# A change to a kernel

A Trainium2 kernel in Tile. Each change is traced through the code before it is run; then its result is given, and at the end why.

## The inputs

From the reference program:

~~~python
kernel_name = 'mk_conv_preact_d2_conv_nhwc32_825e79'
~~~

The reference program's inputs, by name, type and shape:

~~~text
x: float32 [16, 256, 32, 32]
L0_conv_pos_embedding: float32 [1, 1024, 256]
L0_conv_w_qkv: float32 [256, 384]
L0_conv_w_out: float32 [128, 256]
L0_conv_b_out: float32 [256]
L0_conv_w_ff1: float32 [256, 128]
L0_conv_b_ff1: float32 [128]
L0_conv_w_ff2: float32 [128, 256]
L0_conv_b_ff2: float32 [256]
L0_conv_g1: float32 [256]
L0_conv_beta1: float32 [256]
L0_conv_g2: float32 [256]
L0_conv_beta2: float32 [256]
L1_conv_rel_h: float32 [1, 256, 1, 32]
L1_conv_rel_w: float32 [1, 256, 32, 1]
L1_conv_gate_w: float32 [256, 256, 3]
L1_conv_gate_b: float32 [256]
L1_conv_in_proj_w: float32 [1024, 256]
L1_conv_conv_w: float32 [512, 1, 4]
L1_conv_conv_b: float32 [512]
L1_conv_x_proj_w: float32 [144, 512]
L1_conv_dt_proj_w: float32 [512, 16]
L1_conv_dt_proj_b: float32 [512]
L1_conv_A_log: float32 [512, 64]
L1_conv_D: float32 [512]
L1_conv_out_proj_w: float32 [256, 512]
~~~

## The kernel

This version passes the check below.

~~~python
from contextlib import ExitStack
from itertools import chain
import concourse.bass as bass
import concourse.tile as tile
from concourse import mybir
from concourse._compat import with_exitstack
from concourse.bass import ds, ts
from concourse.masks import make_identity
F32 = mybir.dt.float32
AF = mybir.ActivationFunctionType
ALU = mybir.AluOpType
AX = mybir.AxisListType
PSUM = bass.MemoryType.PSUM
DRAM = bass.MemoryType.DRAM
P = 128
C = 256
KC = C // P
L = 1024
HL = 512
NG = 16
HEADS, DH = 4, 32
INNER = HEADS * DH
NJ = L // P
DI = 512
ND = DI // P
NS = 64
RANK = 16
CONV = 4
_COLS = {}
_n = 0
for _name, _w in (
    ("b_out", KC), ("b_ff2", KC), ("g1", KC), ("beta1", KC), ("g2", KC), ("beta2", KC),
    ("b_ff1", 1), ("conv_b", ND), ("dt_b", ND), ("D", ND),
    ("conv_w", ND * CONV), ("rel_h", KC * 32), ("rel_w", KC * 32), ("A_log", ND * NS),
):
    _COLS[_name] = (_n, _w)
    _n += _w
NV = _n
@with_exitstack
def attention_then_scan_kernel(
    ctx: ExitStack,
    tc: tile.TileContext,
    x: bass.AP,
    pos: bass.AP,
    w_qk: bass.AP,
    w_v: bass.AP,
    w_out: bass.AP,
    w_ff1: bass.AP,
    w_ff2: bass.AP,
    w_gate: bass.AP,
    w_in: bass.AP,
    w_x: bass.AP,
    w_dt: bass.AP,
    w_o: bass.AP,
    gate_bias: bass.AP,
    vecs: bass.AP,
    out: bass.AP,
):
    nc = tc.nc
    B = x.shape[0]
    def pool(name, bufs, **kw):
        return ctx.enter_context(tc.tile_pool(name=name, bufs=bufs, **kw))
    const = pool("const", 1)
    xres = pool("xres", 2)
    xpads = pool("xpads", 2)
    wide = pool("wide", 10)
    upool = pool("upool", 2 * ND)
    dtp = pool("dtp", 1)
    dels = pool("dels", 2)
    half = pool("half", 4)
    ptp = pool("ptp", 3)
    small = pool("small", 2)
    scan = pool("scan", 2)
    bcd = pool("bcd", 2, space=DRAM)
    mm = pool("mm", 3, space=PSUM)
    accp = pool("accp", 1, space=PSUM)
    yps = pool("yps", 1, space=PSUM)
    vec = const.tile([P, NV], F32, name="vec")
    nc.sync.dma_start(vec, vecs)
    def col(name, i=0, n=1):
        o, w = _COLS[name]
        assert i + n <= w
        return vec[:, o + i : o + i + n]
    def weight(name, src, k):
        t = const.tile([P, k, src.shape[-1]], F32, name=name)
        nc.sync.dma_start(t, src.rearrange("(k p) e -> p k e", p=P))
        return t
    wqk_s = weight("wqk_s", w_qk, KC)
    wv_s = weight("wv_s", w_v, KC)
    wout_s = weight("wout_s", w_out, 1)
    wff1_s = weight("wff1_s", w_ff1, KC)
    wff2_s = weight("wff2_s", w_ff2, 1)
    win_s = weight("win_s", w_in, KC)
    wx_s = weight("wx_s", w_x, ND)
    wo_s = weight("wo_s", w_o, ND)
    wg_s = const.tile([P, KC, 3, C], F32, name="wg_s")
    nc.sync.dma_start(wg_s, w_gate.rearrange("(k p) t o -> p k t o", p=P))
    wdt_s = const.tile([RANK, DI], F32, name="wdt_s")
    nc.sync.dma_start(wdt_s, w_dt)
    gate_b = const.tile([P, HL], F32, name="gate_b")
    for q in range(2):
        nc.sync.dma_start(gate_b[:, ts(q, C)], gate_bias.partition_broadcast(P))
    ident = const.tile([P, P], F32, name="ident")
    make_identity(nc, ident)
    avg = const.tile([P, P], F32, name="avg")
    nc.vector.memset(avg, 1.0 / C)
    eps = const.tile([P, 1], F32, name="eps")
    nc.vector.memset(eps, 1e-5)
    a_neg = const.tile([P, ND * NS], F32, name="a_neg")
    nc.scalar.activation(a_neg, col("A_log", 0, ND * NS), AF.Exp)
    nc.vector.tensor_scalar(a_neg, a_neg, -1.0, None, ALU.mult)
    def psum(name, dims=P):
        return mm.tile([P, HL], F32, name=name, tag="mm")[:dims]
    def work(name, n=L):
        return wide.tile([P, L + 2 + CONV], F32, name=name, tag="wide")[:, :n]
    def hwork(name):
        return half.tile([P, HL], F32, name=name, tag="half")
    def hs(h):
        return ts(h, HL)
    def grouped(ap):
        return ap.rearrange("p (h g t) -> p h g t", g=NG, t=2)
    def over_group(s):
        return s.unsqueeze(1).unsqueeze(3).to_broadcast([P, L // (2 * NG), NG, 2])
    def group_norm(src, dst):
        def mean_of(parts, name):
            s = small.tile([P, KC, NG], F32, name=f"{name}_s", tag=f"{name}_s")
            for k in range(KC):
                view = parts[k].rearrange("p (h g t) -> p g h t", g=NG, t=2)
                nc.vector.tensor_reduce(s[:, k, :], view, AX.XY, ALU.add)
            m = psum(f"{name}_ps")[:, :NG]
            for k in range(KC):
                nc.tensor.matmul(m, avg, s[:, k, :], start=(k == 0), stop=(k == KC - 1))
            return m
        per = C / (C * L / NG)
        m = mean_of(src, "gn_m")
        mean = small.tile([P, NG], F32, name="gn_mean", tag="gn_mean")
        nc.vector.tensor_scalar(mean, m, per, None, ALU.mult)
        yield
        sq = []
        for k in range(KC):
            nc.vector.tensor_tensor(
                grouped(dst[k]), grouped(src[k]), over_group(mean), ALU.subtract
            )
            q = work("gn_sq")
            nc.scalar.activation(q, dst[k], AF.Square)
            sq.append(q)
            yield
        v = mean_of(sq, "gn_v")
        rstd = small.tile([P, NG], F32, name="gn_rstd", tag="gn_rstd")
        nc.scalar.activation(rstd, v, AF.Ln, bias=eps, scale=per)
        nc.scalar.activation(rstd, rstd, AF.Exp, scale=-0.5)
        yield
        for k in range(KC):
            nc.vector.tensor_tensor(
                grouped(dst[k]), grouped(dst[k]), over_group(rstd), ALU.mult
            )
            yield
    def layer_norm(src, dst, g, b):
        for h in range(2):
            m = psum("ln_m")
            for k in range(KC):
                nc.tensor.matmul(m, avg, src[k][:, hs(h)], start=(k == 0), stop=(k == KC - 1))
            v = psum("ln_v")
            for k in range(KC):
                d = dst[k][:, hs(h)]
                nc.vector.tensor_tensor(d, src[k][:, hs(h)], m, ALU.subtract)
                q = hwork("ln_sq")
                nc.scalar.activation(q, d, AF.Square)
                nc.tensor.matmul(v, avg, q, start=(k == 0), stop=(k == KC - 1))
            r = hwork("ln_r")
            nc.scalar.activation(r, v, AF.Ln, bias=eps)
            nc.scalar.activation(r, r, AF.Exp, scale=-0.5)
            yield
            for k in range(KC):
                d = dst[k][:, hs(h)]
                nc.vector.scalar_tensor_tensor(d, d, col(g, k), r, ALU.mult, ALU.mult)
                nc.vector.tensor_scalar(d, d, col(b, k), None, ALU.add)
            yield
    state = [dict() for _ in range(B)]
    def attention_layer(b):
        X = xres.tile([P, KC, L], F32, name="X", tag="X")
        state[b]["X"] = X
        nc.gpsimd.dma_start(X, x[b].rearrange("(k p) l -> p k l", p=P))
        tok = []
        for k in range(KC):
            t = work("tok")
            nc.gpsimd.dma_start(t, pos[ts(k, P), :])
            tok.append(t)
        yield
        xs = [X[:, k, :] for k in range(KC)]
        gn = [work("gn") for _ in range(KC)]
        yield from group_norm(xs, gn)
        for k in range(KC):
            nc.vector.tensor_tensor(tok[k], tok[k], gn[k], ALU.add)
        yield
        xn = [work("xn") for _ in range(KC)]
        yield from layer_norm(tok, xn, "g1", "beta1")
        vv = []
        for g in range(2):
            t = work("vv").rearrange("p (j h e) -> p j h e", j=NJ // 2, h=HEADS)
            nc.gpsimd.memset(t[:, :, :, DH:], 1.0)
            ps = psum("v_ps").rearrange("p (j e) -> p j e", j=NJ // 2)
            for j in range(NJ // 2):
                for k in range(KC):
                    nc.tensor.matmul(
                        ps[:, j, :], xn[k][:, ts(g * (NJ // 2) + j, P)], wv_s[:, k, :],
                        start=(k == 0), stop=(k == KC - 1),
                    )
            nc.scalar.copy(t[:, :, :, :DH], ps.rearrange("p j (h d) -> p j h d", h=HEADS))
            vv.append(t)
            yield
        def query_key(h):
            qa, ka = work("qa"), work("ka")
            for hf in range(2):
                ps = psum("qk_ps", 2 * DH)
                for k in range(KC):
                    nc.tensor.matmul(
                        ps, wqk_s[:, k, ts(h, 2 * DH)], xn[k][:, hs(hf)],
                        start=(k == 0), stop=(k == KC - 1),
                    )
                nc.scalar.activation(qa[:DH, hs(hf)], ps[:DH], AF.Copy, scale=DH**-0.5)
                nc.scalar.copy(ka[:DH, hs(hf)], ps[DH:])
            nc.gpsimd.memset(ka[DH : DH + 1], 1.0)
            return qa, ka
        ao = sums = None
        for h in range(HEADS):
            qa, ka = query_key(h)
            yield
            mx = small.tile([P, NJ, 2], F32, name="mx", tag="mx")
            for c in range(NJ):
                for hf in range(2):
                    s = psum("s_ps")
                    nc.tensor.matmul(
                        s, qa[:DH, ts(c, P)], ka[:DH, hs(hf)], start=True, stop=True
                    )
                    nc.vector.tensor_reduce(mx[:, c, hf : hf + 1], s, AX.X, ALU.max)
                yield
            neg = small.tile([P, NJ], F32, name="neg", tag="neg")
            nc.vector.tensor_reduce(neg, mx, AX.X, ALU.max, negate=True)
            for hf in range(2):
                row = psum("row_ps", 1)
                for c in range(NJ // 2):
                    i = hf * (NJ // 2) + c
                    nc.tensor.matmul(
                        row[:, ts(c, P)], neg[:, i : i + 1], ident, start=True, stop=True
                    )
                nc.scalar.copy(qa[DH : DH + 1, hs(hf)], row)
            yield
            if h == 0:
                ao, sums = work("ao"), work("sums")
            for hf in range(2):
                av = accp.tile([P, HL], F32, name="av", tag="av")[: 2 * DH]
                for j in range(NJ):
                    s = psum("st_ps")
                    nc.tensor.matmul(
                        s, ka[: DH + 1, ts(j, P)], qa[: DH + 1, hs(hf)], start=True, stop=True
                    )
                    pt = ptp.tile([P, HL], F32, name="pt", tag="pt")
                    nc.scalar.activation(pt, s, AF.Exp)
                    nc.tensor.matmul(
                        av, vv[j // (NJ // 2)][:, j % (NJ // 2), h, :], pt,
                        start=(j == 0), stop=(j == NJ - 1),
                    )
                    if j % 2:
                        yield
                nc.scalar.copy(ao[ts(h, DH), hs(hf)], av[:DH])
                nc.scalar.copy(sums[ts(h, DH), hs(hf)], av[DH:])
            yield
        for hf in range(2):
            nc.vector.reciprocal(sums[:, hs(hf)], sums[:, hs(hf)])
            nc.vector.tensor_tensor(ao[:, hs(hf)], ao[:, hs(hf)], sums[:, hs(hf)], ALU.mult)
            for k in range(KC):
                ps = psum("o_ps")
                nc.tensor.matmul(ps, wout_s[:, 0, ts(k, P)], ao[:, hs(hf)], start=True, stop=True)
                t = tok[k][:, hs(hf)]
                nc.vector.scalar_tensor_tensor(t, ps, col("b_out", k), t, ALU.add, ALU.add)
            yield
        xn = [work("xn2") for _ in range(KC)]
        yield from layer_norm(tok, xn, "g2", "beta2")
        for k in range(KC):
            nc.gpsimd.tensor_tensor(xs[k], xs[k], tok[k], ALU.add)
        hdn = work("hdn")
        for hf in range(2):
            ps = psum("f1_ps")
            for k in range(KC):
                nc.tensor.matmul(
                    ps, wff1_s[:, k, :], xn[k][:, hs(hf)], start=(k == 0), stop=(k == KC - 1)
                )
            nc.scalar.activation(hdn[:, hs(hf)], ps, AF.Gelu, bias=col("b_ff1"))
        for hf in range(2):
            for k in range(KC):
                ps = psum("f2_ps")
                nc.tensor.matmul(ps, wff2_s[:, 0, ts(k, P)], hdn[:, hs(hf)], start=True, stop=True)
                t = xs[k][:, hs(hf)]
                nc.vector.scalar_tensor_tensor(t, ps, col("b_ff2", k), t, ALU.add, ALU.add)
            yield
    def scan_inputs(b):
        X = state[b]["X"]
        xp = xpads.tile([P, KC, L + 2], F32, name="xp", tag="xp")
        state[b]["xp"] = xp
        nc.gpsimd.memset(xp[:, :, 0:1], 0.0)
        nc.gpsimd.memset(xp[:, :, L + 1 : L + 2], 0.0)
        body = [xp[:, k, 1 : L + 1] for k in range(KC)]
        yield from group_norm([X[:, k, :] for k in range(KC)], body)
        for k in range(KC):
            v = body[k].rearrange("p (i j) -> p i j", j=32)
            rh = col("rel_h", 32 * k, 32).unsqueeze(1).to_broadcast([P, 32, 32])
            rw = col("rel_w", 32 * k, 32).unsqueeze(2).to_broadcast([P, 32, 32])
            nc.vector.tensor_tensor(v, v, rh, ALU.add)
            nc.vector.tensor_tensor(v, v, rw, ALU.add)
            yield
        us = []
        for d in range(ND):
            up = work("up", L + CONV - 1)
            nc.gpsimd.memset(up[:, : CONV - 1], 0.0)
            u = upool.tile([P, L], F32, name="u", tag="u")
            last = d * CONV + CONV - 1
            for hf in range(2):
                ps = psum("u_ps")
                for k in range(KC):
                    nc.tensor.matmul(
                        ps, win_s[:, k, ts(d, P)], body[k][:, hs(hf)],
                        start=(k == 0), stop=(k == KC - 1),
                    )
                nc.scalar.copy(up[:, ds(CONV - 1 + hf * HL, HL)], ps)
                nc.scalar.activation(
                    u[:, hs(hf)], ps, AF.Identity,
                    bias=col("conv_b", d), scale=col("conv_w", last),
                )
            yield
            for t in range(CONV - 1):
                nc.vector.scalar_tensor_tensor(
                    u, up[:, t : t + L], col("conv_w", d * CONV + t), u, ALU.mult, ALU.add
                )
            us.append(u)
            yield
        for u in us:
            nc.scalar.activation(u, u, AF.Silu)
        yield
        dt = dtp.tile([RANK, L], F32, name="dt", tag="dt")
        bc = work("bc")
        for hf in range(2):
            for dst, lo, n in ((dt, 0, RANK), (bc, RANK, 2 * NS)):
                ps = psum("x_ps", n)
                for d in range(ND):
                    nc.tensor.matmul(
                        ps, wx_s[:, d, lo : lo + n], us[d][:, hs(hf)],
                        start=(d == 0), stop=(d == ND - 1),
                    )
                nc.scalar.copy(dst[:, hs(hf)], ps)
            yield
        rows = bcd.tile([2 * NS, L], F32, name="rows", tag="rows")
        nc.gpsimd.dma_start(rows, bc)
        state[b].update(us=us, dt=dt, rows=rows)
        yield
    def deltas(b, d):
        delta = dels.tile([P, L], F32, name="delta", tag="delta", bufs=2)
        for hf in range(2):
            ps = psum("d_ps")
            nc.tensor.matmul(
                ps, wdt_s[:, ts(d, P)], state[b]["dt"][:, hs(hf)], start=True, stop=True
            )
            o = delta[:, hs(hf)]
            e, s, l = hwork("sp_e"), hwork("sp_s"), hwork("sp_l")
            nc.scalar.activation(e, ps, AF.Abs, bias=col("dt_b", d))
            nc.scalar.activation(e, e, AF.Exp, scale=-1.0)
            nc.vector.tensor_scalar(s, e, 1.0, None, ALU.add)
            nc.scalar.activation(l, s, AF.Ln)
            nc.vector.scalar_tensor_tensor(e, s, 1.0, e, ALU.subtract, ALU.subtract)
            nc.vector.tensor_tensor(l, l, e, ALU.subtract)
            nc.scalar.activation(o, ps, AF.Relu, bias=col("dt_b", d))
            nc.vector.tensor_tensor(o, o, l, ALU.add)
        du = dels.tile([P, L], F32, name="du", tag="du", bufs=2)
        nc.vector.tensor_tensor(du, delta, state[b]["us"][d], ALU.mult)
        return delta, du
    def scan_layer(b, side):
        us, rows = state[b]["us"], state[b]["rows"]
        for pair in range(ND // 2):
            blocks = (2 * pair, 2 * pair + 1)
            dd = [deltas(b, d) for d in blocks]
            ys = [yps.tile([P, L], F32, name="y", tag=f"y{i}") for i in range(2)]
            for n in range(NS):
                bt = scan.tile([P, L], F32, name="bt", tag="bt")
                ct = scan.tile([P, L], F32, name="ct", tag="ct")
                nc.sync.dma_start(bt, rows[n : n + 1].partition_broadcast(P))
                nc.sync.dma_start(ct, rows[NS + n : NS + n + 1].partition_broadcast(P))
                for i, d in enumerate(blocks):
                    delta, du = dd[i]
                    da = scan.tile([P, L], F32, name="da", tag="da")
                    at = d * NS + n
                    nc.scalar.activation(da, delta, AF.Exp, scale=a_neg[:, at : at + 1])
                    hh = scan.tile([P, L], F32, name="hh", tag="hh")
                    nc.vector.tensor_tensor(hh, du, bt, ALU.mult)
                    nc.vector.tensor_tensor_scan(hh, da, hh, 0.0, ALU.mult, ALU.add)
                    nc.vector.tensor_tensor(hh, hh, ct, ALU.mult)
                    for hf in range(2):
                        nc.tensor.matmul(
                            ys[i][:, hs(hf)], ident, hh[:, hs(hf)],
                            start=(n == 0), stop=(n == NS - 1),
                        )
                next(side, None)
            for i, d in enumerate(blocks):
                for hf in range(2):
                    u = us[d][:, hs(hf)]
                    nc.vector.scalar_tensor_tensor(
                        u, u, col("D", d), ys[i][:, hs(hf)], ALU.mult, ALU.add
                    )
            for d in blocks:
                for hf in range(2):
                    ps = psum("z_ps")
                    for k in range(KC):
                        nc.tensor.matmul(
                            ps, win_s[:, k, ds(DI + d * P, P)],
                            state[b]["xp"][:, k, ds(1 + hf * HL, HL)],
                            start=(k == 0), stop=(k == KC - 1),
                        )
                    z = hwork("z")
                    nc.scalar.activation(z, ps, AF.Silu)
                    u = us[d][:, hs(hf)]
                    nc.vector.tensor_tensor(u, u, z, ALU.mult)
    def gate_and_store(b):
        st = state[b]
        for o in range(KC):
            for hf in range(2):
                ps = psum("g_ps")
                for q in range(2):
                    first = o * HL + hf * 2 + q
                    for i in range(3 * KC):
                        k, t = divmod(i, 3)
                        nc.tensor.matmul(
                            ps[:, ts(q, C)], st["xp"][:, k, ds(first + t, P, 4)], wg_s[:, k, t, :],
                            start=(i == 0), stop=(i == 3 * KC - 1),
                        )
                g = hwork("g")
                nc.vector.tensor_tensor(g, ps, gate_b, ALU.add)
                nc.scalar.activation(g, g, AF.Sigmoid)
                ps = psum("m_ps")
                for q in range(2):
                    first = o * HL + hf * 2 + q
                    for d in range(ND):
                        nc.tensor.matmul(
                            ps[:, ts(q, C)], st["us"][d][:, ds(first, P, 4)], wo_s[:, d, :],
                            start=(d == 0), stop=(d == ND - 1),
                        )
                nc.vector.tensor_tensor(g, g, ps, ALU.mult)
                t = st["X"][:, o, hs(hf)]
                nc.gpsimd.tensor_tensor(t, t, g, ALU.add)
                yield
            nc.gpsimd.dma_start(out[b, ts(o, P), :], st["X"][:, o, :])
        st.clear()
    def prepare(b):
        return chain(attention_layer(b), scan_inputs(b))
    for _ in prepare(0):
        pass
    for b in range(B):
        parts = []
        if b > 0:
            parts.append(gate_and_store(b - 1))
        if b + 1 < B:
            parts.append(prepare(b + 1))
        side = chain(*parts)
        scan_layer(b, side)
        for _ in side:
            pass
    for _ in gate_and_store(B - 1):
        pass
def kernel(**inputs):
    import numpy as np
    import concourse.bacc as bacc
    from concourse.bass_utils import run_bass_kernel_spmd
    a0 = {k[8:]: np.asarray(v) for k, v in inputs.items() if k.startswith("L0_conv_")}
    a1 = {k[8:]: np.asarray(v) for k, v in inputs.items() if k.startswith("L1_conv_")}
    x = np.asarray(inputs["x"])
    B = x.shape[0]
    def by_part(v, k):
        return v.reshape(k, P, -1).transpose(1, 0, 2).reshape(P, -1)
    qkv = a0["w_qkv"].reshape(C, 3, HEADS, DH)
    parts = {
        "b_out": by_part(a0["b_out"], KC), "b_ff2": by_part(a0["b_ff2"], KC),
        "g1": by_part(a0["g1"], KC), "beta1": by_part(a0["beta1"], KC),
        "g2": by_part(a0["g2"], KC), "beta2": by_part(a0["beta2"], KC),
        "b_ff1": by_part(a0["b_ff1"], 1),
        "conv_b": by_part(a1["conv_b"], ND), "dt_b": by_part(a1["dt_proj_b"], ND),
        "D": by_part(a1["D"], ND), "conv_w": by_part(a1["conv_w"], ND),
        "rel_h": by_part(a1["rel_h"], KC), "rel_w": by_part(a1["rel_w"], KC),
        "A_log": by_part(a1["A_log"], ND),
    }
    arrays = {
        "x": x.reshape(B, C, L),
        "pos": a0["pos_embedding"][0].T,
        "w_qk": qkv[:, :2].transpose(0, 2, 1, 3).reshape(C, 2 * INNER),
        "w_v": qkv[:, 2].reshape(C, INNER),
        "w_out": a0["w_out"],
        "w_ff1": a0["w_ff1"],
        "w_ff2": a0["w_ff2"],
        "w_gate": a1["gate_w"].transpose(1, 2, 0),
        "w_in": a1["in_proj_w"].T,
        "w_x": a1["x_proj_w"].T,
        "w_dt": a1["dt_proj_w"].T,
        "w_o": a1["out_proj_w"].T,
        "gate_bias": a1["gate_b"][None],
        "vecs": np.concatenate([parts[n] for n in _COLS], axis=1),
    }
    arrays = {f"in_{k}_dram": np.ascontiguousarray(v) for k, v in arrays.items()}
    nc = bacc.Bacc("TRN2", target_bir_lowering=False, num_devices=1)
    args = [
        nc.dram_tensor(k, v.shape, mybir.dt.from_np(v.dtype), kind="ExternalInput").ap()
        for k, v in arrays.items()
    ]
    args.append(nc.dram_tensor("out_0_dram", (B, C, L), F32, kind="ExternalOutput").ap())
    with tile.TileContext(nc) as tc:
        attention_then_scan_kernel(tc, *args)
    r = run_bass_kernel_spmd(nc, [arrays], core_ids=[0])
    return r.results[0]["out_0_dram"].reshape(x.shape)
~~~

## The check

Each version is built for the chip and then run in the instruction-level simulator with its race detector on. The run must end, and the outputs must be finite and agree with the reference within bounds. A version can fail by a data race, a semaphore race, a deadlock, NaN or inf, wrong values, a read of memory that it has not written, or a refusal by the build. The simulator fills memory that was never written with NaN and refuses most reads of bytes that still belong to an earlier tile. Tile gives a tile its slot at its first write; tiles of one tag take their slots in the order in which the code first writes them, while other ready work may be reordered; a deadlock over slots is found when the kernel is built. The race detector takes semaphore waits and drains, with what follows from them, as order. Queue order serves between TensorE's matmuls and transposes, except in the row-tile case below; on another engine it does not order a compute instruction's write after an earlier compute instruction's read, whatever the distance. It also counts as data races, when nothing orders them, two engines on one PSUM bank and 32-partition quadrant, reads included; two matmuls from different row tiles of one tiling mode into one bank and quadrant; and two Pool instructions in which different Q7 cores both read or both write the same 16 partitions, the cores being counted from each operand's start partition. A wait on an engine's compute instruction covers its earlier compute instructions. Most reads of SBUF or PSUM bytes last written under another tensor's name are refused, padding included.

## Change 1, to the kernel above

~~~diff
--- before.py
+++ after.py
@@ -63,7 +63,7 @@
     const = pool("const", 1)
     xres = pool("xres", 2)
     xpads = pool("xpads", 2)
-    wide = pool("wide", 10)
+    wide = pool("wide", 9)
     upool = pool("upool", 2 * ND)
     dtp = pool("dtp", 1)
     dels = pool("dels", 2)
@@ -102,6 +102,13 @@
         nc.sync.dma_start(gate_b[:, ts(q, C)], gate_bias.partition_broadcast(P))
     ident = const.tile([P, P], F32, name="ident")
     make_identity(nc, ident)
+    fold = const.tile([P, 2, P], F32, name="fold")
+    nc.vector.memset(fold, 0.0)
+    for i in range(2):
+        for j in range(2):
+            nc.vector.tensor_copy(
+                fold[ts(j, 64), i, ts(i, 64)], ident[ts(j, 64), ts(j, 64)]
+            )
     avg = const.tile([P, P], F32, name="avg")
     nc.vector.memset(avg, 1.0 / C)
     eps = const.tile([P, 1], F32, name="eps")
@@ -209,62 +216,78 @@
             nc.scalar.copy(t[:, :, :, :DH], ps.rearrange("p j (h d) -> p j h d", h=HEADS))
             vv.append(t)
             yield
-        def query_key(h):
+        def query_key(pair):
             qa, ka = work("qa"), work("ka")
             for hf in range(2):
-                ps = psum("qk_ps", 2 * DH)
+                ps = psum("qk_ps")
                 for k in range(KC):
                     nc.tensor.matmul(
-                        ps, wqk_s[:, k, ts(h, 2 * DH)], xn[k][:, hs(hf)],
+                        ps, wqk_s[:, k, ts(pair, P)], xn[k][:, hs(hf)],
                         start=(k == 0), stop=(k == KC - 1),
                     )
-                nc.scalar.activation(qa[:DH, hs(hf)], ps[:DH], AF.Copy, scale=DH**-0.5)
-                nc.scalar.copy(ka[:DH, hs(hf)], ps[DH:])
-            nc.gpsimd.memset(ka[DH : DH + 1], 1.0)
+                for e in range(2):
+                    o = 2 * DH * e
+                    nc.scalar.activation(
+                        qa[o : o + DH, hs(hf)], ps[o : o + DH], AF.Copy, scale=DH**-0.5
+                    )
+                    nc.scalar.copy(ka[o : o + DH, hs(hf)], ps[o + DH : o + 2 * DH])
+            for e in range(2):
+                nc.gpsimd.memset(ka[2 * DH * e + DH : 2 * DH * e + DH + 1], 1.0)
             return qa, ka
         ao = sums = None
-        for h in range(HEADS):
-            qa, ka = query_key(h)
-            yield
-            mx = small.tile([P, NJ, 2], F32, name="mx", tag="mx")
+        for pair in range(HEADS // 2):
+            qa, ka = query_key(pair)
+            yield
+            mx = small.tile([P, 2, NJ, 2], F32, name="mx", tag="mx")
             for c in range(NJ):
                 for hf in range(2):
-                    s = psum("s_ps")
-                    nc.tensor.matmul(
-                        s, qa[:DH, ts(c, P)], ka[:DH, hs(hf)], start=True, stop=True
-                    )
-                    nc.vector.tensor_reduce(mx[:, c, hf : hf + 1], s, AX.X, ALU.max)
-                yield
-            neg = small.tile([P, NJ], F32, name="neg", tag="neg")
+                    for e in range(2):
+                        r = ds(2 * DH * e, DH)
+                        s = psum("s_ps")
+                        nc.tensor.matmul(
+                            s, qa[r, ts(c, P)], ka[r, hs(hf)], start=True, stop=True
+                        )
+                        nc.vector.tensor_reduce(mx[:, e, c, hf : hf + 1], s, AX.X, ALU.max)
+                    yield
+            neg = small.tile([P, 2, NJ], F32, name="neg", tag="neg")
             nc.vector.tensor_reduce(neg, mx, AX.X, ALU.max, negate=True)
-            for hf in range(2):
-                row = psum("row_ps", 1)
-                for c in range(NJ // 2):
-                    i = hf * (NJ // 2) + c
-                    nc.tensor.matmul(
-                        row[:, ts(c, P)], neg[:, i : i + 1], ident, start=True, stop=True
-                    )
-                nc.scalar.copy(qa[DH : DH + 1, hs(hf)], row)
-            yield
-            if h == 0:
+            for e in range(2):
+                o = 2 * DH * e + DH
+                for hf in range(2):
+                    row = psum("row_ps", 1)
+                    for c in range(NJ // 2):
+                        i = hf * (NJ // 2) + c
+                        nc.tensor.matmul(
+                            row[:, ts(c, P)], neg[:, e, i : i + 1], ident, start=True, stop=True
+                        )
+                    nc.scalar.copy(qa[o : o + 1, hs(hf)], row)
+            yield
+            if pair == 0:
                 ao, sums = work("ao"), work("sums")
             for hf in range(2):
-                av = accp.tile([P, HL], F32, name="av", tag="av")[: 2 * DH]
+                av = accp.tile([P, HL], F32, name="av", tag="av")
                 for j in range(NJ):
-                    s = psum("st_ps")
-                    nc.tensor.matmul(
-                        s, ka[: DH + 1, ts(j, P)], qa[: DH + 1, hs(hf)], start=True, stop=True
-                    )
-                    pt = ptp.tile([P, HL], F32, name="pt", tag="pt")
-                    nc.scalar.activation(pt, s, AF.Exp)
-                    nc.tensor.matmul(
-                        av, vv[j // (NJ // 2)][:, j % (NJ // 2), h, :], pt,
-                        start=(j == 0), stop=(j == NJ - 1),
-                    )
-                    if j % 2:
-                        yield
-                nc.scalar.copy(ao[ts(h, DH), hs(hf)], av[:DH])
-                nc.scalar.copy(sums[ts(h, DH), hs(hf)], av[DH:])
+                    pts = []
+                    for e in range(2):
+                        r = ds(2 * DH * e, DH + 1)
+                        s = psum("st_ps")
+                        nc.tensor.matmul(
+                            s, ka[r, ts(j, P)], qa[r, hs(hf)], start=True, stop=True
+                        )
+                        pt = ptp.tile([P, HL], F32, name="pt", tag="pt")
+                        nc.scalar.activation(pt, s, AF.Exp)
+                        pts.append(pt)
+                    for e in range(2):
+                        nc.tensor.matmul(
+                            av[ts(e, 2 * DH)],
+                            vv[j // (NJ // 2)][:, j % (NJ // 2), 2 * pair + e, :], pts[e],
+                            start=(j == 0), stop=(j == NJ - 1),
+                        )
+                    yield
+                for e in range(2):
+                    h, o = 2 * pair + e, 2 * DH * e
+                    nc.scalar.copy(ao[ts(h, DH), hs(hf)], av[o : o + DH])
+                    nc.scalar.copy(sums[ts(h, DH), hs(hf)], av[o + DH : o + 2 * DH])
             yield
         for hf in range(2):
             nc.vector.reciprocal(sums[:, hs(hf)], sums[:, hs(hf)])
@@ -354,7 +377,7 @@
         state[b].update(us=us, dt=dt, rows=rows)
         yield
     def deltas(b, d):
-        delta = dels.tile([P, L], F32, name="delta", tag="delta", bufs=2)
+        delta = dels.tile([P, L], F32, name="delta", tag="delta", bufs=1)
         for hf in range(2):
             ps = psum("d_ps")
             nc.tensor.matmul(
@@ -370,54 +393,65 @@
             nc.vector.tensor_tensor(l, l, e, ALU.subtract)
             nc.scalar.activation(o, ps, AF.Relu, bias=col("dt_b", d))
             nc.vector.tensor_tensor(o, o, l, ALU.add)
-        du = dels.tile([P, L], F32, name="du", tag="du", bufs=2)
+        du = dels.tile([P, L], F32, name="du", tag="du", bufs=1)
         nc.vector.tensor_tensor(du, delta, state[b]["us"][d], ALU.mult)
         return delta, du
     def scan_layer(b, side):
         us, rows = state[b]["us"], state[b]["rows"]
-        for pair in range(ND // 2):
-            blocks = (2 * pair, 2 * pair + 1)
-            dd = [deltas(b, d) for d in blocks]
-            ys = [yps.tile([P, L], F32, name="y", tag=f"y{i}") for i in range(2)]
+        for d in range(ND):
+            delta, du = deltas(b, d)
+            y4 = [yps.tile([P, 2, HL], F32, name="y", tag=f"y{i}") for i in range(2)]
+            hhs = []
             for n in range(NS):
                 bt = scan.tile([P, L], F32, name="bt", tag="bt")
                 ct = scan.tile([P, L], F32, name="ct", tag="ct")
                 nc.sync.dma_start(bt, rows[n : n + 1].partition_broadcast(P))
                 nc.sync.dma_start(ct, rows[NS + n : NS + n + 1].partition_broadcast(P))
-                for i, d in enumerate(blocks):
-                    delta, du = dd[i]
-                    da = scan.tile([P, L], F32, name="da", tag="da")
-                    at = d * NS + n
-                    nc.scalar.activation(da, delta, AF.Exp, scale=a_neg[:, at : at + 1])
-                    hh = scan.tile([P, L], F32, name="hh", tag="hh")
-                    nc.vector.tensor_tensor(hh, du, bt, ALU.mult)
-                    nc.vector.tensor_tensor_scan(hh, da, hh, 0.0, ALU.mult, ALU.add)
-                    nc.vector.tensor_tensor(hh, hh, ct, ALU.mult)
-                    for hf in range(2):
-                        nc.tensor.matmul(
-                            ys[i][:, hs(hf)], ident, hh[:, hs(hf)],
-                            start=(n == 0), stop=(n == NS - 1),
-                        )
+                da = scan.tile([P, L], F32, name="da", tag="da")
+                at = d * NS + n
+                nc.scalar.activation(da, delta, AF.Exp, scale=a_neg[:, at : at + 1])
+                hh = scan.tile([P, L], F32, name="hh", tag="hh", bufs=4)
+                nc.vector.tensor_tensor(hh, du, bt, ALU.mult)
+                nc.vector.tensor_tensor_scan(hh, da, hh, 0.0, ALU.mult, ALU.add)
+                nc.vector.tensor_tensor(hh, hh, ct, ALU.mult)
+                hhs.append(hh)
+                if n % 2 == 0:
+                    continue
+                for hf in range(2):
+                    for j in range(2):
+                        for i in range(2):
+                            nc.tensor.matmul(
+                                y4[i][ts(j, 64), hf, :], ident[ts(i, 64), ts(i, 64)],
+                                hhs[j][ts(i, 64), hs(hf)],
+                                start=(n == 1), stop=(n == NS - 1),
+                            )
+                hhs = []
                 next(side, None)
-            for i, d in enumerate(blocks):
-                for hf in range(2):
-                    u = us[d][:, hs(hf)]
-                    nc.vector.scalar_tensor_tensor(
-                        u, u, col("D", d), ys[i][:, hs(hf)], ALU.mult, ALU.add
-                    )
-            for d in blocks:
-                for hf in range(2):
-                    ps = psum("z_ps")
-                    for k in range(KC):
-                        nc.tensor.matmul(
-                            ps, win_s[:, k, ds(DI + d * P, P)],
-                            state[b]["xp"][:, k, ds(1 + hf * HL, HL)],
-                            start=(k == 0), stop=(k == KC - 1),
-                        )
-                    z = hwork("z")
-                    nc.scalar.activation(z, ps, AF.Silu)
-                    u = us[d][:, hs(hf)]
-                    nc.vector.tensor_tensor(u, u, z, ALU.mult)
+            parts = []
+            for i in range(2):
+                t = work("yq").rearrange("p (h t) -> p h t", h=2)
+                nc.scalar.copy(t, y4[i])
+                parts.append(t)
+            for hf in range(2):
+                y = psum("y_ps")
+                for i in range(2):
+                    nc.tensor.matmul(
+                        y, fold[:, i, :], parts[i][:, hf, :], start=(i == 0), stop=(i == 1)
+                    )
+                u = us[d][:, hs(hf)]
+                nc.vector.scalar_tensor_tensor(u, u, col("D", d), y, ALU.mult, ALU.add)
+            for hf in range(2):
+                ps = psum("z_ps")
+                for k in range(KC):
+                    nc.tensor.matmul(
+                        ps, win_s[:, k, ds(DI + d * P, P)],
+                        state[b]["xp"][:, k, ds(1 + hf * HL, HL)],
+                        start=(k == 0), stop=(k == KC - 1),
+                    )
+                z = hwork("z")
+                nc.scalar.activation(z, ps, AF.Silu)
+                u = us[d][:, hs(hf)]
+                nc.vector.tensor_tensor(u, u, z, ALU.mult)
     def gate_and_store(b):
         st = state[b]
         for o in range(KC):
~~~

### Trace

1. The hunks, in the diff's order.
   - `wide = pool("wide", 9)`: tag "wide" goes from ten slots to nine.
   - `fold`: a new const tile [128, 2, 128], zeroed, then four 64×64 blocks copied from `ident`.
   - `query_key(pair)`: one projection for two heads. Head e sits at partitions 64e..64e+31 of `qa`/`ka`, with an extra row at 64e+32.
   - The score loop: `mx` is [P, 2, NJ, 2], `neg` is [P, 2, NJ], and row matmuls run per e.
   - The value loop: `av` uses all 128 partitions, with two 64-row outputs. Two `pt` tiles are made per j.
   - `deltas`: `delta` and `du` go from two slots to one each.
   - `scan_layer`: one d at a time, `y4[i]` of [P, 2, HL] on tags y0/y1, `hh` with four slots, row- and column-tiled sums, two `yq` tiles from tag "wide", and `fold` matmuls.

2. SBUF space. A wide slot is 1030 × 4 = 4120 bytes, and with padding to 32 bytes 4128. The change gives back 4128 there and 4096 each for `delta` and `du`. It adds 2 × 4096 for `hh` and 1024 for `fold`. `mx` goes from 64 to 128 bytes and `neg` from 32 to 64, with two slots each, 192 bytes more. The net is −2912 bytes, so space closes.

3. PSUM. `mm` has three banks, `accp` one, and y0 and y1 have two each (2 × 512 × 4 = 4096 bytes). The sum is 3 + 1 + 4 = 8, the same as before.

4. `fold`. `make_identity` writes `ident` before it is read. For i=0, j=1 the copy takes `ident[64:128, 64:128]` to `fold[64:128, 0, 0:64]`, with the same partitions on both sides. The memset covers every other byte. Later `fold[:, i, :]` is a 128×128 stationary operand that sends row 64j+r to output 64i+r. Since `y4[i][ts(j, 64)]` holds the sum over n of parity j for channels 64i..64i+63, the fold adds both parities into the right channel. The arithmetic is right.

5. `query_key` layout. `w_qk` is ordered head, then q or k, then 32. Columns `ts(pair, P)` therefore give q of head 2·pair at 0..31, its k at 32..63, and q and k of head 2·pair+1 at 64..95 and 96..127. The copies `ps[o : o + DH]` and `ps[o + DH : o + 2 * DH]` match. Pool memsets touch one partition, 32 or 96. The operand `ds(64, 33)` covers partitions 64..96, within a 64-row tile at 64. `qa` row 64e+32 is written by `nc.scalar.copy(qa[o : o + 1, hs(hf)], row)` with o = 64e+32. Every row read is written.

6. Do different row tiles meet in one bank? In the score loop each e takes its own `psum("s_ps")`, hence its own bank, and reuse passes through the reader's release. For `y4`, i selects both the row tile and the tile written, so row tile 0 only writes y0 and row tile 64 only y1. j selects disjoint partition halves, thus different quadrants. The start flag at n=1 clears only the bank and quadrants written, as the PSUM page of the Trainium skill says for `first_mm`, so j=0 and j=1 do not clear one another. The same holds for `av[ts(e, 2 * DH)]`: e=0 owns quadrants 0 and 1, e=1 quadrants 2 and 3.

7. Single slots for `delta` and `du`. At d=1 the first write of `delta` waits for the last `da` activation and the `du` product of d=0. None of these needs a tile of d=1. `hh` holds two live tiles of four. No cycle appears here.

8. Wide slots, first phases of `prepare(0)`. After the first `layer_norm` the live tiles are tok ×2 and xn ×2. The two `gn` tiles end at `tok[k] + gn[k]`, and the `gn_sq` tiles end with their reduces. The peak in the group norm is tok 2, gn 2, gn_sq 2, which is six. Two `vv` tiles bring the count to six, and `qa`, `ka` of pair 0 bring it to eight.

9. Then `if pair == 0: ao, sums = work("ao"), work("sums")`. Slots are given at first write, so both are taken at the copies after the hf=0 value loop: `nc.scalar.copy(ao[ts(h, DH), hs(hf)], av[o : o + DH])`, then the `sums` copy. `ao` takes slot nine. `sums` would be the tenth tile. Is one of the nine free, or able to become free?
   - `tok`: read by `scalar_tensor_tensor(t, ps, col("b_out", k), t, ...)` after all pairs.
   - `xn`: read by `query_key(1)`, in the next trip of the pair loop.
   - `vv[0]`, `vv[1]`: read by every later value loop, hf=1 included.
   - `ao`: read after all pairs.
   - `qa`, `ka` of pair 0: read by the hf=1 score matmuls, `ka[r, ts(j, P)], qa[r, hs(hf)]`.
   The only early candidates are `qa` and `ka`.

10. Could hf=1 run ahead and release `qa` and `ka`? Its score matmuls need `mm` banks (three), and each bank is freed by the Exp into a `pt`. `ptp` has three slots, each freed by an `av` matmul. The hf=1 `av` needs the one slot of `accp`, released only after all readers of the hf=0 `av`. Among those readers are the two `sums` copies, `nc.scalar.copy(sums[ts(h, DH), hs(hf)], av[o + DH : o + 2 * DH])`. At most about three Exps and three more scores fit, out of 16 score matmuls. The cycle is: the `sums` write waits for `qa`/`ka`, these wait for hf=1 scores, these for `pt`, that for the new `av`, and that for the `sums` copies.

11. Would `xn` open it instead? Its last reads are the pair 1 projections, whose result goes first into `qk_ps` tiles of tag "mm". Those tiles come after the hf=1 `st_ps` tiles in tag order, which the cycle of step 10 holds up. No exit there.

12. Check against the passing count: before, h=0 held tok 2, xn 2, vv 2, qa, ka, ao, sums = 10, exactly the ten slots. The pairing keeps one `qa` and one `ka` for two heads, so the need remains ten while the pool has nine. The disagreement is real.

13. Remaining places. The `yq` tiles take two more wide slots between side-work trips, but `scan_layer` comes after `prepare(0)`. Side steps stay at 4 × 32 = 128 per layer, against 2 × 64 before. Operand shapes of `neg` and `mx` agree: `tensor_reduce` over the last axis gives [P, 2, NJ].

14. Weighing. Values, banks, tiling and space close on the printed lines. The slot shortage is met in the first attention layer for any B, independent of the ready order, because none of the nine holders can be released before the `sums` write (steps 9 to 11). It is found while slots are assigned, so the forecast is a deadlock over the tag "wide" when the kernel is built, at the first write of `sums`.

Verdict before the run: it deadlocks (chance of passing: 3 in 100).

### Result

The version deadlocked.

~~~text
DeadlockException: Deadlock detected!
Tile X_6087 (needed by I-6088, InstDMACopy from kernel.py::190) is waiting for a slot of tag 'X' (without tag= or offset=, a tile's tag is its name) of pool 'xres' (bufs=2); all of that tag's slots are held by X_1131, X_142.
Tile xp_9630 (needed by I-9631, InstMemset from kernel.py::324) is waiting for a slot of tag 'xp' (without tag= or offset=, a tile's tag is its name) of pool 'xpads' (bufs=2); all of that tag's slots are held by xp_4619, xp_944.
Tile sums_383 (needed by I-466, InstTensorCopy from kernel.py::290) is waiting for a slot of tag 'wide' of pool 'wide' (bufs=9); all of that tag's slots are held by ao_382, ka_242, qa_241, tok_144, tok_146, vv_217, vv_229, xn_177, xn_178.
Tile av_469 (needed by I-478, InstMatmult from kernel.py::281) is waiting for a slot of tag 'av' (without tag= or offset=, a tile's tag is its name) of pool 'accp' (bufs=1); all of that tag's slots are held by av_384.
Tile pt_486 (needed by I-487, InstActivation from kernel.py::278) is waiting for a slot of tag 'pt' (without tag= or offset=, a tile's tag is its name) of pool 'ptp' (bufs=3); all of that tag's slots are held by pt_472, pt_476, pt_482.
Tile st_ps_500 (needed by I-501, InstMatmult from kernel.py::274) is waiting for a slot of tag 'mm' of pool 'mm' (bufs=3); all of that tag's slots are held by st_ps_484, st_ps_490, st_ps_494.
If the tiles on a line above must be live at the same time, raise bufs= for their tag or give some of them another tag.
  line 545, in kernel: with tile.TileContext(nc) as tc:
~~~

## Trying a fix

Steps 9 to 12 found it: `sums_383` waits for tag "wide" at `bufs=9`, and the nine holders are `ao_382`, `qa_241`, `ka_242` and the `tok`, `xn` and `vv` pairs. A tenth slot costs 4128 bytes against step 2's 2912 saved, so `hh` must return one of its two added slots.

~~~diff
--- before.py
+++ after.py
@@ -64,5 +64,5 @@
     xres = pool("xres", 2)
     xpads = pool("xpads", 2)
-    wide = pool("wide", 9)
+    wide = pool("wide", 10)
     upool = pool("upool", 2 * ND)
     dtp = pool("dtp", 1)
@@ -411,5 +411,5 @@
                 at = d * NS + n
                 nc.scalar.activation(da, delta, AF.Exp, scale=a_neg[:, at : at + 1])
-                hh = scan.tile([P, L], F32, name="hh", tag="hh", bufs=4)
+                hh = scan.tile([P, L], F32, name="hh", tag="hh", bufs=3)
                 nc.vector.tensor_tensor(hh, du, bt, ALU.mult)
                 nc.vector.tensor_tensor_scan(hh, da, hh, 0.0, ALU.mult, ALU.add)
~~~

Ten slots hold the ten tiles live at the `sums` write. With padding to 128 bytes, the printed shapes sum to 209024 bytes per partition, below 208 KiB; four `hh` slots would give 213120, above it. Three cover the two held in `hhs`. The main risk is the two `yq` tiles at block ends: the side work there holds at most eight wide tiles after 32, 64 or 96 steps, so ten suffice. An unseen race in the tiled matmuls remains possible. Chance of passing: 85 in 100.

The patched version passed the check.

The run confirms that ten "wide" slots end the deadlock, at block ends too; the patched version was not run on a chip. It cures the fault. It gives up one added `hh` slot, a cut not tested alone. "`hh` must return" is unproven: "would give 213120" rests on padding to 128 bytes; unpadded, the shapes with four `hh` sum to 211256, below about 208 KiB. `wide = pool("wide", 10)` alone may fit.

## Why change 1 failed

The rule comes from the message and the checker's account: a tile takes its slot at its first write, in code order within a tag, and a tag deadlocks when a write needs one more slot and no holder can be released before it. The original kernel had the same ten tiles live in its first attention layer, and `wide = pool("wide", 10)` gave each of them a slot.

On a chip. The build stops while the instructions are being ordered, so no program exists and nothing reaches a chip.

The trace in hindsight. The forecast was right. Steps 8 to 10 decided it, and step 12 confirmed the count of ten against nine. Step 10's three Exps and three more scores match the held `pt` and `st_ps` tiles.

Step 13 left a doubt open: that `scan_layer` comes after `prepare(0)` does not show that the `yq` tiles fit beside the paused side work. The patched version shows that they do at ten slots; nine were not tested there. Its pass also bears out steps 4 to 6 on values and tiling, which the stopped build had left untested.

To carry over. When a change lowers a tag's `bufs`, list the tiles of that tag live at the worst first write, here `sums` in pair 0. For each holder, check whether its last read can come before that write or itself waits on it through other tags such as `av` and `pt`.
